# A change to a kernel

A Trainium2 kernel in raw Bass. Each change is traced through the code before it is run; then its result is given, and at the end why.

## The inputs

From the reference program:

~~~python
kernel_name = 'mk_audio_tower_d1_tok_audfeat1024_r4_b59509'
~~~

The reference program's inputs, by name, type and shape:

~~~text
x: float32 [64, 1, 750]
L0_tok_w1: float32 [32, 1, 15]
L0_tok_b1: float32 [32]
L0_tok_w2: float32 [64, 32, 7]
L0_tok_b2: float32 [64]
L0_tok_w3: float32 [256, 64, 9]
L0_tok_b3: float32 [256]
L0_tok_w4: float32 [256, 8, 3]
L0_tok_b4: float32 [256]
L0_tok_w5: float32 [256, 256, 1]
L0_tok_b5: float32 [256]
L0_tok_rope_freqs: float32 [8]
L0_tok_norm_w: float32 [256]
L0_attn_w_qkv: float32 [256, 3072]
L0_attn_w_out: float32 [1024, 256]
L0_attn_b_out: float32 [256]
L0_attn_ln_gamma: float32 [256]
L0_attn_ln_beta: float32 [256]
L0_ffn_Wg: float32 [256, 8]
L0_ffn_W1: float32 [8, 256, 512]
L0_ffn_W2: float32 [8, 512, 256]
~~~

## The kernel

This version passes the check below. Parts that the changes do not touch are left out, as marked.

~~~python
from contextlib import ExitStack
import concourse.bass as bass
from concourse import mybir
F32 = mybir.dt.float32
F32R = mybir.dt.float32r
BF16 = mybir.dt.bfloat16
ALU = mybir.AluOpType
ACT = mybir.ActivationFunctionType
AX = mybir.AxisListType
P = 128
CLIPS = 64
FRAMES = 5
DIM = 256
KC = DIM // P
# ... lines 15 to 17 left out
EXPERTS, HIDDEN = 8, 512
HK = HIDDEN // P
# ... lines 20 to 23 left out
STACKS = -(-GROUPS // Q4)
SLOTS = STACKS * P
# ... lines 26 to 42 left out
BANK = 512
# ... lines 44 to 46 left out
PAIR_COUNT = HC // 2
UNITS = STACKS * PAIR_COUNT
# ... lines 49 to 56 left out
TURN_BANK = (0, 0, 5)
ORDER = ((0, 0), (0, 1), (0, 2), (1, 0), (1, 1), (1, 2), (2, 0), (2, 1), (3, 0), (3, 1), (2, 2), (3, 2))
UP_BANK = (1, 2, 3, 0)
ACC_BANK = (4, 6)
SHARE_BANK = (7, 5)
FINAL_BANK = (1, 2, 3)
REAL = CLIPS * FRAMES
# ... lines 64 to 70 stand in the diff
PIECE = ECOLS // PIECES
SCALE = float(HEAD_DIM) ** -0.5
PI = 3.14159265358979
TWO_PI_HI, TWO_PI_MID, TWO_PI_LO = 6.28125, 1.9353071693331003e-03, 1.025271e-11
ROUNDER = 12582912.0
LN_EPS, RMS_EPS, ATT_EPS, TOP_EPS = 1e-5, 1e-8, 1e-6, 1e-8
COL_B1, COL_B2, COL_B3, COL_B4, COL_FRAME, COL_FREQ, COL_PHASE, COL_SIGN, SMALL = 0, 1, 2, 4, 6, 7, 39, 71, 103
# ... lines 78 to 81 left out
def build(nc, xw, small, w2, w3, w45, rows, consts, w_qkv, w_out, W1, W2, out):
    with ExitStack() as ctx:
        def sb(name, shape, dt=F32, life=ctx):
            return life.enter_context(nc.sbuf_tensor(name, shape, dt))
        def sem(name):
            return ctx.enter_context(nc.semaphore(name))
# ... lines 88 to 136 left out
        table = sb("table", [P, 32])
        x5 = sb("x5", [P, STACKS, DIM])
        ropa = sb("ropa", [P, STACKS, DIM])
        ropb = sb("ropb", [P, STACKS, DIM])
        h = sb("h", [P, STACKS, DIM])
        xn = sb("xn", [P, STACKS, DIM])
        power = sb("power", [P, STACKS])
# ... lines 144 to 149 stand in the diff
        xT_lo = sb("xT_lo", [P, KC, SLOTS], F32R)
        hb = sb("hb", [P, STACKS, DIM])
        cos_n, sin_n = hb[:, 0, :], hb[:, 1, :]
        bout_hi = hb[:, 2, :].bitcast(F32R)
        prob = sb("prob", [P, DEPTH, Q4 * 2, 32])
        probT = sb("probT", [P, DEPTH, Q4 * 2, 32])
        smax = sb("smax", [P, DEPTH, Q4 * 2])
        ssum = sb("ssum", [P, DEPTH, Q4 * 2])
        gate_hi = sb("gate_hi", [P, KC, EXPERTS], F32R)
        gate_lo = sb("gate_lo", [P, KC, EXPERTS], F32R)
# ... lines 160 to 173 left out
        ps = ctx.enter_context(nc.psum_tensor("ps", [P, 8, BANK], F32))
# ... lines 175 to 180 left out
        pad_zero, edge_zero = sem("pad_zero"), sem("edge_zero")
        table_n, eps_ready = sem("table_n"), sem("eps_ready")
        const_ready, prob_zero = sem("const_ready"), sem("prob_zero")
        conv1_mm, conv1_act = sem("conv1_mm"), sem("conv1_act")
        conv2_mm, conv2_act = sem("conv2_mm"), sem("conv2_act")
        conv3_mm, conv3_act = sem("conv3_mm"), sem("conv3_act")
        conv4_mm, conv4_act = sem("conv4_mm"), sem("conv4_act")
# ... lines 188 to 193 stand in the diff
        stat_ready = [None] + [sem(f"stat_ready{i}") for i in range(1, 4)]
        mv_ready = [None] + [sem(f"mv_ready{i}") for i in range(1, 4)]
        h_ready = sem("h_ready")
        xn_ready, xT_mm, xT_high, xT_low = sem("xn_ready"), sem("xT_mm"), sem("xT_high"), sem("xT_low")
        raw_low_pool = sem("raw_low_pool")
        qkv_high, qkv_low, qkv_low_pool = sem("qkv_high"), sem("qkv_low"), sem("qkv_low_pool")
        proj_mm, proj_out = sem("proj_mm"), sem("proj_out")
# ... lines 201 to 207 left out
        gate_mm, g_step, g_exp, den_ready = sem("gate_mm"), sem("g_step"), sem("g_exp"), sem("den_ready")
# ... lines 209 to 213 left out
        spread_mm, share_out = sem("spread_mm"), sem("share_out")
        acc_out, final_mm, final_dve, final_act = sem("acc_out"), sem("final_mm"), sem("final_dve"), sem("final_act")
        stored, stored_act = sem("stored"), sem("stored_act")
        def v(s, *halves):
            return ("project", [("v", s, half) for half in halves])
        def qk(p, first=0, end=4):
            return ("project", [(kind, hc) for hc in (2 * p, 2 * p + 1) for kind in "qk"][first:end])
# ... lines 221 to 227 stand in the diff
        first_unit = [ORDER.index((0, s)) for s in range(STACKS)]
        last_unit = [ORDER.index((PAIR_COUNT - 1, s)) for s in range(STACKS)]
        items = [it for what, some in plan if what == "project" for it in some]
        item_at = {it: i for i, it in enumerate(items)}
        def proj_bank(i):
            last = i - (len(items) - len(LAST_PROJ_BANK))
            return LAST_PROJ_BANK[last] if last >= 0 else PROJ_BANK + i % PROJ_BANKS
# ... lines 235 to 238 left out
        def slot_free(engine, it):
            p = it[1] // 2
            if p >= 2:
                engine.wait_ge(score_mm, max(u for u in range(UNITS) if ORDER[u][0] == p - 2) + 1)
        piece_order = [4, 5, 0, 2, 1, 3]
        def piece_of(it):
            if it[0] == "v":
# ... lines 246 to 255 stand in the diff
                late_after[e] += [(e + 2, 2), (e + 2, 3)]
            if e >= 2 and e + 3 < EXPERTS:
                late_after[e] += [(e + 4, 0), (e + 4, 1)]
        def late_with(n):
            some, m = late_after[n // HK], n % HK + len(late_after[n // HK]) - HK
            return some[m:m + 1] if m >= 0 else []
        split_order = [it for some in (*split_after.values(), *late_first.values(), *late_after.values()) for it in some]
        def for_pool(j, piece):
            return (j, piece) not in by_dve
        high_at = {it: i + 1 for i, it in enumerate(split_order)}
        low_at = {it: sum(for_pool(*o) == for_pool(*it) for o in split_order[:i + 1])
# ... lines 267 to 281 left out
        def up_at(n):
            return ps[:, UP_BANK[n % HK], 0:REAL]
        def share_ps(e):
            return ps[:, SHARE_BANK[e % 2], 0:REAL]
        def square_at(n):
            return up_at(n) if n >= AHEAD * HK else relu[:, n, :]
        def parts_ready(pe, e, part):
            for piece in (2 * part, 2 * part + 1):
                pe.wait_ge(raw_high, high_at[e + 1, piece])
                pe.wait_ge(raw_low_pool if for_pool(e + 1, piece) else raw_low, low_at[e + 1, piece])
# ... lines 292 to 294 left out
        def product(pe, dst, pairs, start=True, stop=True):
            for i, ((w_hi, w_lo), (x_hi, x_lo)) in enumerate(pairs):
                pe.matmul(dst, w_hi, x_hi, start=(start and i == 0), stop=False)
                pe.matmul(dst, w_hi, x_lo, start=False, stop=False)
                last = pe.matmul(dst, w_lo, x_hi, start=False, stop=(stop and i == len(pairs) - 1))
            return last
        def product_high(pe, dst, pairs):
            for i, ((w_hi, w_lo), (x_hi, x_lo)) in enumerate(pairs):
                pe.matmul(dst, w_hi, x_hi, start=(i == 0), stop=False)
                pe.matmul(dst, w_hi, x_lo, start=False, stop=False)
        def product_rest(pe, dst, pairs):
            for i, ((w_hi, w_lo), (x_hi, x_lo)) in enumerate(pairs):
                last = pe.matmul(dst, w_lo, x_hi, start=False, stop=(i == len(pairs) - 1))
            return last
# ... lines 309 to 316 left out
        def _(sp):
# ... lines 318 to 324 left out
            def load_qkv(some):
                for i in some:
# ... lines 327 to 337 left out
            for j in range(EXPERTS + 1):
# ... lines 339 to 341 left out
                elif j > RAW_SLOTS:
                    if j == RAW_SLOTS + 1:
                        sp.wait_ge(s_turn, UNITS)
                    for piece in range(PIECES):
                        it = (j - RAW_SLOTS, piece)
                        sp.wait_ge(raw_high, high_at[it])
                        sp.wait_ge(raw_low_pool if for_pool(*it) else raw_low, low_at[it])
# ... lines 349 to 364 left out
        def _(pe):
            def keep_warm(n, bank, columns=BANK):
                for _ in range(n):
                    pe.matmul(ps[:, bank, 0:columns], zeros[:, 0:P], zeros[:, 0:columns], start=True, stop=True)
            pe.wait_ge(zeros_ready, 1)
            keep_warm(WARM[0], 7)
# ... lines 371 to 380 left out
            def bias(s):
                pe.matmul(ps[:, CONV5_BANK[s], 0:DIM], ones_s[:], b5_s[:], start=True, stop=False)
            keep_warm(WARM[1], 6)
# ... lines 384 to 397 left out
            bias(2)
# ... lines 399 to 419 left out
            for s in (0, 1):
                bias(s)
            pe.wait_ge(conv4_act, KC)
            for s in range(STACKS):
                for k in range(KC):
                    mm = pe.matmul(ps[:, CONV5_BANK[s], 0:DIM], h4[:, k, P * s:P * (s + 1)], w5_s[:, k, :],
# ... lines 426 to 432 stand in the diff
            def split_ready(n):
                pe.wait_ge(xT_high, n)
                pe.wait_ge(xT_low, n)
            def copied(i):
                pe.wait_ge(proj_out, i + 1)
                if items[i][0] == "k":
                    pe.wait_ge(k_rest, k_count(i))
            def project(some):
                for it in some:
                    i = item_at[it]
                    piece = piece_order.index(piece_of(it)) + 1
                    pe.wait_ge(qkv_high, piece)
                    pe.wait_ge(qkv_low, piece)
# ... lines 446 to 449 left out
                    if it[0] == "v":
                        _, s, half = it
                        at = 2 * INNER + half * BANK
                        pairs = [((xT_hi[:, k, P * s:P * (s + 1)], xT_lo[:, k, P * s:P * (s + 1)]),
                                  (qkv_hi[:, k, at:at + BANK], qkv_lo[:, k, at:at + BANK])) for k in range(KC)]
                        pe.wait_ge(xT_high, s + 1)
                        product_high(pe, ps[:, bank, :], pairs)
                        pe.wait_ge(xT_low, s + 1)
                        mm = product_rest(pe, ps[:, bank, :], pairs)
                    else:
                        at = (0 if it[0] == "q" else INNER) + it[1] * P
                        mm = product(pe, ps[:, bank, 0:TOK],
                                     [((qkv_hi[:, k, at:at + P], qkv_lo[:, k, at:at + P]),
                                       (moving(xT_hi, k), moving(xT_lo, k))) for k in range(KC)])
# ... lines 464 to 500 left out
            def out_project(u):
                s, p, quads = unit_of(u)
                dst = ps[:, OUT_BANK[s], 0:DIM]
                if u == first_unit[s]:
                    if s == 0:
                        pe.wait_ge(wout_ready, PIECES)
                        pe.wait_ge(bout_ready, 4)
                    copied(max(i for i in range(len(items)) if proj_bank(i) == OUT_BANK[s]))
                    pe.matmul(dst, ones_rl[:], bout_rl[:], start=True, stop=False)
                pe.wait_ge(att_high, u + 1)
                pe.wait_ge(att_low, u + 1)
                a = slice(P * s, P * (s + 1))
                mm = product(pe, dst, [((att_hi[:, hc, a], att_lo[:, hc, a]), (wout_hi[:, hc, :], wout_lo[:, hc, :]))
                                       for hc in (2 * p, 2 * p + 1)], start=False, stop=(u == last_unit[s]))
                if u == last_unit[s]:
                    mm.then_inc(out_mm, 1)
            pe.wait_ge(ld_consts, 16)
            keep_warm(WARM[2], 6)
            turn(0, 0, 0)
            keep_warm(WARM[3], 6)
            def fill(steps):
                for what, arg in steps:
                    if what == "turn 1":
                        turn(0, arg, arg)
                    elif what == "out":
                        out_project(arg)
                    else:
                        if arg[0][0] != "v":
                            split_ready(STACKS)
                        project(arg)
            fill(before_units)
            for u in range(UNITS):
                scores(u)
                fill(fill_a[u])
# ... lines 535 to 541 stand in the diff
                    pe.wait_ge(out_read, 1)
                at, real = TILE * s, min(TILE, REAL - TILE * s)
                whole, rest = divmod(real, GT)
                for m in range(KC):
                    dst, src = ps[:, ACC_BANK[m], :], h[:, s, P * m:P * (m + 1)]
                    if s == 0:
                        pe.matmul(dst[:, 0:REAL], zeros[:, 0:P], zeros[:, 0:REAL], start=True, stop=False)
                    pe.matmul(dst[:, at:at + GT * whole], src, ident_s.rearrange("p (g t) -> p g t", t=32)[:, 0:whole, 0:GT],
                              start=False, stop=False, skip_group_check=True)
# ... lines 551 to 565 stand in the diff
                for m in some:
                    n = HK * e + m
                    if HK <= n <= AHEAD * HK + HK - 1:
                        pe.wait_ge(relu_out, n - HK + 1)
                    elif n >= HK:
                        pe.wait_ge(hid_low, n - HK + 1)
                    pairs = []
                    for k in range(KC):
                        at = k * HIDDEN + P * m
                        pairs.append(((exp_hi[:, slot, at:at + P], exp_lo[:, slot, at:at + P]),
                                      (xT_hi[:, k, first:end], xT_lo[:, k, first:end])))
# ... lines 577 to 587 stand in the diff
                    mm = pe.transpose(ps[0:2 * EXPERTS, SHARE_BANK[1], TILE * s:TILE * (s + 1)],
                                      croot_rl[0:TILE, s, :].bitcast(F32), ident_s[0:TILE, 0:TILE])
                mm.then_inc(root_turned, 1)
            def spread(e):
                pe.wait_ge(spread_ready, 1)
                if e == 0:
                    pe.wait_ge(sel_ready, 1)
# ... lines 595 to 599 left out
            def down(e, m, some=range(HK)):
# ... lines 601 to 603 left out
                for k in some:
# ... lines 605 to 610 left out
                    dst = ps[:, ACC_BANK[m], 0:REAL]
# ... lines 612 to 615 left out
                    if k == HK - 1:
                        mm.then_inc(down_mm, 1)
            def turn_out(m):
                pe.wait_ge(acc_out, m + 1)
                for i in range(STACKS):
                    n = min(P, REAL - P * i)
                    mm = pe.transpose(ps[0:n, FINAL_BANK[i], P * m:P * (m + 1)], acc_s[:, m, P * i:P * i + n], ident_s)
# ... lines 623 to 640 stand in the diff
            turn_roots()
            up(1, range(2, HK))
            spread(0)
            spread(1)
            up(2)
            down(0, 0)
            down(0, 1)
            spread(2)
            for e in range(1, EXPERTS - 1):
                down(e, 0)
                down(e, 1)
                if e + 2 < EXPERTS:
                    spread(e + 2)
                    up(e + 2)
# ... lines 655 to 660 left out
        def _(act):
# ... lines 662 to 667 left out
            for r in range(SETS):
# ... lines 669 to 675 left out
                if edge:
                    rows_, e = edge
                    act.activation(h1[rows_, at + e:at + e + CLIPS], ps[rows_, r, e:e + CLIPS], ACT.Gelu, bias=b1[rows_, :])
                act.activation(h1[:, at + lo:at + hi], ps[:, r, lo:hi], ACT.Gelu, bias=b1).then_inc(conv1_act, 1)
            act.wait_ge(pad_zero, 1)
            for c, (q0, q1) in enumerate(C2_PAIRS):
                act.wait_ge(conv2_mm, c + 1)
                at = PAD3 // 2 + q0
                act.activation(h2[:, at:at + q1 - q0, :].rearrange("p a b -> p (a b)"), ps[:, CONV2_BANK[c], 0:CLIPS * (q1 - q0)],
                               ACT.Gelu, bias=small_s[:, COL_B2:COL_B2 + 1]).then_inc(conv2_act, 1)
            act.wait_ge(angle, 8)
            act.activation(table[:], ang[:, 5, :], ACT.Sin).then_inc(sines, 1)
            for m in range(KC):
                act.wait_ge(conv3_mm, m + 1)
                act.activation(h3[:, m, 1:1 + FRAMES, :].rearrange("p a b -> p (a b)"), ps[:, 2 + m, 0:FRAMES * CLIPS],
                               ACT.Gelu, bias=small_s[:, COL_B3 + m:COL_B3 + m + 1]).then_inc(conv3_act, 1)
            act.wait_ge(pad_zero, 3)
            for m in range(KC):
                act.wait_ge(conv4_mm, m + 1)
                bias = small_s[:, COL_B4 + m:COL_B4 + m + 1]
# ... lines 696 to 698 left out
                act.activation(dst[:, 0:FULL_GROUPS, 0:GT].rearrange("p g (b t) -> p g b t", t=FRAMES),
                               src[:, 0:full, :].rearrange("p (g b) t -> p g b t", b=GROUP_CLIPS), ACT.Gelu, bias=bias)
                act.activation(dst[:, FULL_GROUPS, 0:REST_CLIPS * FRAMES].rearrange("p (b t) -> p b t", t=FRAMES),
                               src[:, full:CLIPS, :], ACT.Gelu, bias=bias).then_inc(conv4_act, 1)
# ... lines 703 to 708 left out
            def scaled(s):
                act.wait_ge(root[0], s + 1)
                act.wait_ge(rope_y, s + 1)
                act.activation(h[:, s, :], ropa[:, s, :], ACT.Copy, scale=rstd[:, 0, s:s + 1]).then_inc(h_ready, 1)
            def turned(n, s, bank):
                act.wait_ge(xT_mm, STACKS * n + s + 1)
                act.activation(turned_to(xT_hi, n, s), turned_ps(n, s, bank), ACT.Copy).then_inc(xT_high, 1)
            def copy_out(some):
                for it in some:
# ... lines 718 to 735 left out
            def exponentials(u):
                act.wait_ge(s_shift, u + 1)
                e = prob[:, u % DEPTH, :, 0:GT]
                act.activation(e, e, ACT.Exp, scale=SCALE).then_inc(s_exp, 1)
            def attended(u):
                act.wait_ge(pv_mm, u + 1)
                if u == 0:
                    act.wait_ge(att_zero, 1)
                dst, src = att_copy(att_hi, u)
                act.activation(dst, src, ACT.Copy).then_inc(att_high, 1)
            def split(j, piece):
                act.wait_ge(ld_raw[j % RAW_SLOTS], 32 * (j // RAW_SLOTS + 1))
                if j <= SPLIT_SLOTS:
                    act.wait_ge(proj_mm, len(items))
                elif piece < PIECES // 2:
                    act.wait_ge(up_mm, HK * (j - SPLIT_SLOTS))
                else:
                    act.wait_ge(down_mm, down_done(j - SPLIT_SLOTS - 1))
                a = slice(PIECE * piece, PIECE * (piece + 1))
                dst = exp_hi[:, (j - 1) % SPLIT_SLOTS, :]
                act.activation(dst[:, a], raw[:, j % RAW_SLOTS, a], ACT.Copy).then_inc(raw_high, 1)
            def follow(steps):
                for what, arg in steps:
                    if what == "project":
                        copy_out(arg)
                    elif what == "turn 1":
                        turned(0, arg, arg)
            turned(0, 0, 0)
            follow(before_units)
            for s in range(STACKS):
                scaled(s)
            for u in range(UNITS):
                exponentials(u)
                follow(fill_a[u])
# ... lines 770 to 779 stand in the diff
            act.activation(ghalf[0:TILE], logit[0:TILE], ACT.Exp, scale=0.5).then_inc(g_exp, 1)
            for n in range(AHEAD * HK):
                act.wait_ge(up_mm, n + 1)
                act.activation(relu[:, n, :], up_at(n), ACT.Relu).then_inc(relu_out, 1)
                for it in late_first.get(n, []):
                    split(*it)
            for e in range(EXPERTS):
                for m in range(HK):
# ... lines 788 to 793 left out
                    for it in late_with(n):
                        split(*it)
            for m in range(KC):
                act.wait_ge(down_mm, down_done(EXPERTS - 1) - KC + m + 1)
                act.activation(acc_s[:, m, :], ps[:, ACC_BANK[m], 0:REAL], ACT.Copy).then_inc(acc_out, 1)
# ... lines 799 to 803 left out
        def _(pool):
# ... lines 805 to 817 left out
            def inverse_root(kind, s, src, scale, eps):
                pool.tensor_scalar(var[:, kind, s:s + 1], src, scale, eps, ALU.mult, ALU.add).then_inc(rstd_var, 1)
                n_root[0] += 1
                pool.wait_ge(rstd_var, n_root[0])
                pool.tensor_tensor(rstd[:, kind, s:s + 1], var[:, kind, s:s + 1], power[:, 0:1], ALU.pow)\
                    .then_inc(root[kind], 1)
            def rms_root(s):
                inverse_root(0, s, ssq[:, s:s + 1], 1.0 / DIM, RMS_EPS)
            def joint_root(s):
                pool.wait_ge(squares, s + 1)
                pool.tensor_scalar(ssq[:, STACKS + s:STACKS + s + 1], ssq[:, s:s + 1], LN_EPS / DIM, LN_EPS * RMS_EPS,
                                   ALU.mult, ALU.add).then_inc(eps_ready, 1)
                pool.wait_ge(mv_ready[1], s + 1)
                pool.wait_ge(eps_ready, s + 1)
                pool.tensor_tensor(var[:, 1, s:s + 1], mv[:, 0, s, 1:2], ssq[:, STACKS + s:STACKS + s + 1], ALU.add)\
# ... lines 833 to 835 left out
                pool.tensor_tensor(rstd[:, 1, s:s + 1], var[:, 1, s:s + 1], power[:, 0:1], ALU.pow).then_inc(root[1], 1)
            def ln_root(kind, s):
                pool.wait_ge(mv_ready[kind], s + 1)
                inverse_root(kind, s, mv[:, kind - 1, s, 1:2], 1.0, ATT_EPS if kind == 2 else LN_EPS)
# ... lines 840 to 865 left out
            for s in range(STACKS):
                pool.tensor_tensor(hb[:, s, :], h[:, s, :], rows_s[:, ROW_BETA, :], ALU.add).then_inc(hb_ready, 1)
            def normed(u):
                pool.wait_ge(s_inv, u + 1)
                e = prob[:, u % DEPTH, :, 0:GT]
                pool.tensor_tensor(e, e, ssum[:, u % DEPTH, :, None].broadcast_to([P, Q4 * 2, GT]), ALU.mult)\
                    .then_inc(s_norm, 1)
            def split(j, piece):
                a = slice(PIECE * piece, PIECE * (piece + 1))
                slot = (j - 1) % SPLIT_SLOTS
                pool.wait_ge(raw_high, high_at[j, piece])
                pool.tensor_tensor(exp_lo[:, slot, a], raw[:, j % RAW_SLOTS, a], exp_hi[:, slot, a].bitcast(F32),
                                   ALU.subtract).then_inc(raw_low_pool, 1)
            def split_out(piece):
                a = slice(PIECE * piece, PIECE * (piece + 1))
# ... lines 881 to 883 left out
                pool.wait_ge(wout_high, piece + 1)
                pool.tensor_tensor(lo[:, a], raw[:, 0, a], hi[:, a].bitcast(F32), ALU.subtract).then_inc(wout_ready, 1)
            for u in range(UNITS):
                normed(u)
                if u < PIECES:
                    split_out(u)
# ... lines 890 to 906 stand in the diff
                for j, piece in late_after[e]:
                    split(j, piece)
        @block.vector
        def _(dve):
            dve.memset(zeros[:], 0.0).then_inc(zeros_ready, 1)
            edge = CLIPS * (BLOCKS - 1)
# ... lines 913 to 923 left out
            angle_step(dve.tensor_scalar(ang[:, 0, :], small_s[:, COL_FREQ:COL_FREQ + 32],
                                         small_s[:, COL_FRAME:COL_FRAME + 1], None, ALU.mult))
            angle_step(dve.tensor_tensor(ang[:, 1, :], ang[:, 0, :], phase, ALU.add))
            angle_step(dve.tensor_scalar(ang[:, 2, :], ang[:, 1, :], 1.0 / (2 * PI), ROUNDER, ALU.mult, ALU.add))
            angle_step(dve.tensor_scalar(ang[:, 2, :], ang[:, 2, :], ROUNDER, None, ALU.subtract))
            angle_step(dve.scalar_tensor_tensor(out=ang[:, 3, :], in0=ang[:, 2, :], scalar=-TWO_PI_HI, in1=ang[:, 0, :],
                                                op0=ALU.mult, op1=ALU.add))
            angle_step(dve.scalar_tensor_tensor(out=ang[:, 4, :], in0=ang[:, 2, :], scalar=-TWO_PI_MID, in1=ang[:, 3, :],
                                                op0=ALU.mult, op1=ALU.add))
            angle_step(dve.tensor_tensor(ang[:, 3, :], ang[:, 4, :], phase, ALU.add))
# ... lines 934 to 948 left out
            dve.tensor_tensor(table[:], table[:], small_s[:, COL_SIGN:COL_SIGN + 32], ALU.mult).then_inc(table_ready, 1)
            dve.wait_ge(table_ready, 1)
            dve.wait_ge(ld_norm, 16)
            for part, at in ((cos_n, 0), (sin_n, 16)):
                dve.tensor_tensor(part.rearrange("p (h d) -> p h d", d=16), table[:, None, at:at + 16].broadcast_to([P, 16, 16]),
                                  rows_s[:, ROW_NORM, :].rearrange("p (h d) -> p h d", d=16), ALU.mult).then_inc(table_n, 1)
# ... lines 955 to 958 left out
            def rope_products(s):
# ... lines 960 to 962 left out
                dve.tensor_tensor(ropa[:, s, :], x5[:, s, :], cos_n, ALU.mult).then_inc(rope_part, 1)
                x, b, sn = (v[:].rearrange("p (h d) -> p h d", d=16) for v in (x5[:, s, :], ropb[:, s, :], sin_n))
                for i in range(2):
                    dve.tensor_tensor(b[:, :, i::2], x[:, :, 1 - i::2], sn[:, :, i::2], ALU.mult).then_inc(rope_part, 1)
            def rope_sum(s):
                dve.wait_ge(rope_part, 3 * (s + 1))
                dve.tensor_tensor(ropa[:, s, :], ropa[:, s, :], ropb[:, s, :], ALU.add).then_inc(rope_y, 1)
            def moments(kind, s, src, ready, count):
# ... lines 971 to 973 left out
                dve.bn_aggr(mv[:, kind - 1, s, :], stats[:, s, :]).then_inc(mv_ready[kind], 1)
            def normalize(kind, s):
                src = ropa if kind == 1 else h
                dve.wait_ge(root[kind], s + 1)
                dve.wait_ge(mv_ready[kind], s + 1)
                dve.tensor_scalar(xn[:, s, :], src[:, s, :], mv[:, kind - 1, s, 0:1], rstd[:, kind, s:s + 1],
                                  ALU.subtract, ALU.mult).then_inc(xn_ready, 1)
            def turned(n, s, bank):
                dve.wait_ge(xT_high, STACKS * n + s + 1)
                dve.tensor_tensor(turned_to(xT_lo, n, s), turned_ps(n, s, bank), turned_to(xT_hi, n, s).bitcast(F32),
                                  ALU.subtract).then_inc(xT_low, 1)
# ... lines 985 to 988 left out
            normalize(1, 0)
            rope_sum(1)
            moments(1, 1, ropa, rope_y, 2)
            turned(0, 0, 0)
            rope_products(2)
            normalize(1, 1)
            rope_sum(2)
            moments(1, 2, ropa, rope_y, 3)
            turned(0, 1, 1)
            normalize(1, 2)
            turned(0, 2, 2)
# ... lines 1000 to 1002 left out
            def k_copy(steps):
                for it in (it for what, some in steps if what == "project" for it in some if it[0] == "k"):
# ... lines 1005 to 1016 left out
            dve.tensor_copy(gate_hi[:], gate_s).then_inc(gate_split, 1)
            dve.wait_ge(gate_split, 1)
            dve.tensor_tensor(gate_lo[:], gate_s, gate_hi[:].bitcast(F32), ALU.subtract).then_inc(gate_split, 1)
# ... lines 1020 to 1032 left out
            def sums(u):
                dve.wait_ge(s_exp, u + 1)
                dve.tensor_reduce(ssum[:, u % DEPTH], prob[:, u % DEPTH, :, 0:GT], AX.X, ALU.add).then_inc(s_sum, 1)
# ... lines 1036 to 1044 left out
            def attended(u):
                dve.wait_ge(att_high, u + 1)
                (dst, src), (hi, _) = att_copy(att_lo, u), att_copy(att_hi, u)
                dve.tensor_tensor(dst, src, hi.bitcast(F32), ALU.subtract).then_inc(att_low, 1)
            def split(j, piece):
                dve.wait_ge(raw_high, high_at[j, piece])
                a = slice(PIECE * piece, PIECE * (piece + 1))
                dst, hi = exp_lo[:, (j - 1) % SPLIT_SLOTS, :], exp_hi[:, (j - 1) % SPLIT_SLOTS, :]
                dve.tensor_tensor(dst[:, a], raw[:, j % RAW_SLOTS, a], hi[:, a].bitcast(F32), ALU.subtract)\
                   .then_inc(raw_low, 1)
            def out_stats(s):
                if s == 0:
                    dve.wait_ge(ld_rows, 16)
                dve.wait_ge(out_mm, s + 1)
                dve.bn_stats(stats[:, s, :], ps[:, OUT_BANK[s], 0:DIM]).then_inc(stat_ready[2], 1)
            def out_mean(s):
                dve.wait_ge(stat_ready[2], s + 1)
                dve.bn_aggr(mv[:, 1, s, :], stats[:, s, :]).then_inc(mv_ready[2], 1)
            def centred(s):
                dve.wait_ge(mv_ready[2], s + 1)
                dve.scalar_tensor_tensor(out=ropa[:, s, :], in0=ps[:, OUT_BANK[s], 0:DIM], scalar=mv[:, 1, s, 0:1],
                                         in1=rows_s[:, ROW_GAMMA, :], op0=ALU.subtract, op1=ALU.mult).then_inc(out_read, 1)
            def residual(s):
                dve.wait_ge(out_read, s + 1)
                dve.wait_ge(root[2], s + 1)
                dve.wait_ge(hb_ready, s + 1)
                dve.scalar_tensor_tensor(out=h[:, s, :], in0=ropa[:, s, :], scalar=rstd[:, 2, s:s + 1],
                                         in1=hb[:, s, :], op0=ALU.mult, op1=ALU.add).then_inc(h_ready, 1)
# ... lines 1073 to 1112 stand in the diff
            def gate():
                n_gate = [0]
                def step(ins):
                    n_gate[0] += 1
                    ins.then_inc(g_step, 1)
                    dve.wait_ge(g_step, n_gate[0])
                def wide(x):
                    return x[0:TILE, :, None].broadcast_to([TILE, STACKS, EXPERTS])
                logits = ps[0:TILE, SHARE_BANK[0], 0:STACKS * EXPERTS].rearrange("p (s e) -> p s e", s=STACKS)
                exps = gprob[0:TILE, :, 0:EXPERTS]
                dve.wait_ge(gate_mm, STACKS)
                step(dve.tensor_reduce(gmax[0:TILE], logits, AX.X, ALU.max))
                step(dve.tensor_tensor(logit[0:TILE], logits, wide(gmax), ALU.subtract))
                dve.wait_ge(g_exp, 1)
                for s in range(STACKS):
                    dve.max(gtop[0:TILE, s, :], gprob[0:TILE, s, 0:EXPERTS])
                step(dve.tensor_reduce(gsum[0:TILE], exps, AX.X, ALU.add))
                step(dve.scalar_tensor_tensor(out=gden[0:TILE, 1, :], in0=gsum[0:TILE], scalar=TOP_EPS,
                                              in1=gtop[0:TILE, :, 0], op0=ALU.mult, op1=ALU.add))
                dve.tensor_tensor(gden[0:TILE, 0, :], gden[0:TILE, 1, :], gtop[0:TILE, :, 1], ALU.add).then_inc(den_ready, 1)
                step(dve.tensor_copy(gfind[0:TILE, :, 0:2], gtop[0:TILE, :, 0:2]))
                for s in range(STACKS - 1):
                    dve.match_replace(gleft[0:TILE, s, :], gfind[0:TILE, s, :], gprob[0:TILE, s, :], -2.0)
                step(dve.match_replace(gleft[0:TILE, STACKS - 1, :], gfind[0:TILE, STACKS - 1, :],
                                       gprob[0:TILE, STACKS - 1, :], -2.0))
                dve.wait_ge(g_exp, 2)
                step(dve.scalar_tensor_tensor(out=ghalf[0:TILE], in0=gleft[0:TILE, :, 0:EXPERTS], scalar=-1.5,
                                              in1=ghalf[0:TILE], op0=ALU.is_lt, op1=ALU.mult))
                dve.wait_ge(root_ready, 1)
                step(dve.tensor_tensor(croot[0:TILE], ghalf[0:TILE],
                                       gden[0:TILE, 1, :, None].broadcast_to([TILE, STACKS, EXPERTS]), ALU.mult))
            def rise(n):
                if n < AHEAD * HK:
                    dve.wait_ge(relu_out, n + 1)
                    dve.wait_ge(spread_mm, n // HK + 1)
                    dve.tensor_tensor(relu[:, n, :], share_ps(n // HK), relu[:, n, :], ALU.mult).then_inc(relu_done, 1)
# ... lines 1149 to 1158 left out
                dve.scalar_tensor_tensor(out=relu[:, n % (2 * HK), :], in0=up_at(n), scalar=0.0, in1=share[:, e % 2, :],
                                         op0=ALU.max, op1=ALU.mult).then_inc(relu_done, 1)
            def low_part(n):
                dve.wait_ge(sq_done, n + 1)
                dve.wait_ge(hid_high, n + 1)
                if n >= 2 * HK:
                    dve.wait_ge(down_mm, down_done(n // HK - 2))
                dve.tensor_tensor(hid_lo[:, n % (2 * HK), :], square_at(n), hid_hi[:, n % (2 * HK), :].bitcast(F32),
                                  ALU.subtract).then_inc(hid_low, 1)
            gate()
            dve.tensor_copy(croot_rl[0:TILE, :, 0:EXPERTS], croot[0:TILE]).then_inc(root_split, 1)
# ... lines 1170 to 1183 stand in the diff
                low_part(n)
                rise(n + 2)
                low_part(n + 1)
                rise(n + 3)
                low_part(n + 2)
                low_part(n + 3)
            for i in (0, 2):
# ... lines 1191 to 1194 left out
def kernel(**inputs):
# ... lines 1196 to 1203 left out
    before = S1 * (PER - 1) + PAD1
# ... lines 1205 to 1245 left out
    gate = a["L0_ffn_Wg"].reshape(KC, P, EXPERTS).transpose(1, 0, 2).reshape(P, -1)
    pick = np.zeros((P, EXPERTS), f)
    pick[:2 * EXPERTS] = np.tile(np.eye(EXPERTS, dtype=f), (2, 1))
    arrays["consts"] = np.concatenate([np.eye(P, dtype=f), mask_q, mask_k, gate, pick], 1)
# ... lines 1250 to 1261 left out
~~~

## The check

Each version is built for the chip and then run in the instruction-level simulator with its race detector on. The run must end, and the outputs must be finite and agree with the reference within bounds. A version can fail by a data race, a semaphore race, a deadlock, NaN or inf, wrong values, a read of memory that it has not written, or a refusal by the build. The simulator fills memory that was never written with NaN and refuses most reads of bytes that still belong to an earlier tile.

## Change 1, to the kernel above

~~~diff
--- before.py
+++ after.py
@@ -64,7 +64,7 @@
 TILE = GT * Q4
 AHEAD = 2
 WARM = (6, 5, 9, 2)
-TAIL_WARM = (2, 4, 2, 2)
+TAIL_WARM = (3, 2, 1)
 RAW_SLOTS, SPLIT_SLOTS = 4, 3
 ECOLS = KC * HIDDEN + HK * DIM
 PIECES = 4
@@ -144,6 +144,7 @@
         ssq = sb("ssq", [P, 2 * STACKS])
         var = sb("var", [P, 4, STACKS])
         rstd = sb("rstd", [P, 4, STACKS])
+        shifted = sb("shifted", [P, STACKS])
         stats = sb("stats", [P, STACKS, 6])
         mv = sb("mv", [P, 3, STACKS, 2])
         xT_hi = sb("xT_hi", [P, KC, SLOTS], F32R)
@@ -188,6 +189,7 @@
         conv5_mm, conv5_act = sem("conv5_mm"), sem("conv5_act")
         angle, sines, table_ready = sem("angle"), sem("sines"), sem("table_ready")
         gate_split, zeros_ready = sem("gate_split"), sem("zeros_ready")
+        mean_turned, shift_ready, xn_act = sem("mean_turned"), sem("shift_ready"), sem("xn_act")
         rope_part, rope_y = sem("rope_part"), sem("rope_y")
         squares, rstd_var = sem("squares"), sem("rstd_var")
         root = [sem(f"root{i}") for i in range(4)]
@@ -221,7 +223,7 @@
         before_units = [v(0, 0), ("turn 1", 1), v(0, 1), v(1, 0), ("turn 1", 2), v(1, 1), qk(0), v(2, 0)]
         fill_a = {0: [qk(1, 0, 1)], 1: [qk(1, 1, 3)], 2: [qk(1, 3, 4), v(2, 1)], 3: [qk(2, 0, 2)], 4: [qk(2, 2, 4)],
                   5: [qk(3, 0, 1), ("out", 0)], 6: [qk(3, 1, 3)], 7: [qk(3, 3, 4), ("out", 3)], 8: [("out", 1), ("out", 4)],
-                  9: [("out", 2), ("out", 6)], 10: [("out", 5), ("out", 7)], 11: [("out", 8)]}
+                  9: [("out", 2), ("out", 6)], 10: [("out", 5), ("out", 8)], 11: [("out", 7)]}
         fill_b = {u: [] for u in range(UNITS)}
         fill_b[UNITS - 1] = [("out", 9)]
         plan = before_units + [it for u in range(UNITS) for it in (*fill_a[u], *fill_b[u])]
@@ -246,10 +248,10 @@
                 return 4 + it[2]
             return (0 if it[0] == "q" else 2) + it[1] // 4
         split_after = {u: [] for u in range(UNITS)}
-        split_after[7], split_after[8], split_after[9] = [(1, 0), (1, 1)], [(2, 0), (2, 1), (3, 0)], [(1, 2), (1, 3), (3, 1)]
-        split_after[10], split_after[11] = [(2, 2), (2, 3)], [(3, 2), (3, 3)]
+        split_after[7], split_after[8], split_after[9] = [(1, 0), (1, 1)], [(2, 0), (2, 1)], [(3, 0), (1, 2)]
+        split_after[10], split_after[11] = [(3, 1), (2, 2)], [(1, 3), (2, 3), (3, 2), (3, 3)]
         late_first = {4: [(4, 0)], 5: [(4, 1)], 7: [(5, 0), (5, 1)]}
-        by_dve = [(1, 0), (2, 0), (3, 1), (2, 2), (2, 3), (5, 0)]
+        by_dve = [(3, 1), (2, 2), (2, 3), (5, 0)]
         late_after = {e: [] for e in range(EXPERTS)}
         for e in range(1, EXPERTS - 1):
             if e + 1 >= SPLIT_SLOTS:
@@ -426,7 +428,10 @@
                                    start=False, stop=(k == KC - 1))
                 mm.then_inc(conv5_mm, 1)
             def turn(n, s, bank):
-                pe.wait_ge(xn_ready, STACKS * n + s + 1)
+                if n == 1 and s < STACKS - 1:
+                    pe.wait_ge(xn_act, s + 1)
+                else:
+                    pe.wait_ge(xn_ready, s + 1 if n == 0 else STACKS + 1)
                 for k in range(KC):
                     mm = pe.transpose(ps[:, bank, P * k:P * (k + 1)], xn[:, s, P * k:P * (k + 1)], ident_s)
                 mm.then_inc(xT_mm, 1)
@@ -535,7 +540,6 @@
                 if u >= 1:
                     pv(u - 1)
                 fill(fill_b[u])
-            keep_warm(TAIL_WARM[0], ACC_BANK[0])
             def add_residual(s):
                 pe.wait_ge(h_ready, STACKS + s + 1)
                 if s == 0:
@@ -551,15 +555,15 @@
                     if rest:
                         pe.matmul(dst[:, at + GT * whole:at + real], src, ident_s[:, 32 * whole:32 * whole + rest],
                                   start=False, stop=False, skip_group_check=True)
+            out_project(UNITS - 2)
             pv(UNITS - 1)
-            out_project(UNITS - 2)
+            keep_warm(TAIL_WARM[0], ACC_BANK[0])
+            out_project(UNITS - 1)
             add_residual(0)
-            out_project(UNITS - 1)
             add_residual(1)
             turn(1, 0, TURN_BANK[0])
             pe.wait_ge(out_read, 2)
             keep_warm(TAIL_WARM[1], SHARE_BANK[0])
-            split_ready(STACKS + 1)
             def up(e, some=range(HK), first=0, end=REAL):
                 parts_ready(pe, e, 0)
                 slot = e % SPLIT_SLOTS
@@ -577,11 +581,16 @@
                     mm = product(pe, ps[:, UP_BANK[m], first:end], pairs)
                     if end == REAL:
                         mm.then_inc(up_mm, 1)
-            def gate(s):
+            def gate_pairs(s):
                 a = slice(TILE * s, TILE * (s + 1))
-                product(pe, ps[0:TILE, SHARE_BANK[0], EXPERTS * s:EXPERTS * (s + 1)],
-                        [((xT_hi[:, k, a], xT_lo[:, k, a]), (gate_hi[:, k, :], gate_lo[:, k, :]))
-                         for k in range(KC)]).then_inc(gate_mm, 1)
+                return (ps[0:TILE, SHARE_BANK[0], EXPERTS * s:EXPERTS * (s + 1)],
+                        [((xT_hi[:, k, a], xT_lo[:, k, a]), (gate_hi[:, k, :], gate_lo[:, k, :])) for k in range(KC)])
+            def gate_high(s):
+                pe.wait_ge(xT_high, STACKS + s + 1)
+                product_high(pe, *gate_pairs(s))
+            def gate_rest(s):
+                pe.wait_ge(xT_low, STACKS + s + 1)
+                product_rest(pe, *gate_pairs(s)).then_inc(gate_mm, 1)
             def turn_roots():
                 pe.wait_ge(root_split, 2)
                 for s in range(STACKS):
@@ -623,18 +632,18 @@
                     if m == KC - 1:
                         mm.then_inc(final_mm, 1)
             pe.wait_ge(gate_split, 2)
-            gate(0)
-            up(0, range(0, 1), 0, TILE)
+            gate_high(0)
+            add_residual(2)
+            gate_rest(0)
+            turn(1, 1, TURN_BANK[1])
             keep_warm(TAIL_WARM[2], UP_BANK[2])
-            turn(1, 1, TURN_BANK[1])
-            add_residual(2)
-            keep_warm(TAIL_WARM[3], UP_BANK[2])
             pe.wait_ge(out_read, STACKS)
             turn(1, 2, TURN_BANK[2])
-            split_ready(STACKS + 2)
-            gate(1)
-            split_ready(STACKS + 3)
-            gate(2)
+            gate_high(1)
+            up(0, range(0, 1), 0, TILE)
+            gate_rest(1)
+            gate_high(2)
+            gate_rest(2)
             up(0, range(0, 1), TILE, REAL)
             up(0, range(1, HK))
             up(1, range(0, 2))
@@ -770,10 +779,17 @@
                 if u >= 1:
                     attended(u - 1)
                 follow(fill_b[u])
+                if u == UNITS - 1:
+                    attended(u)
                 for j, piece in split_after[u]:
                     split(j, piece)
-            attended(UNITS - 1)
+            def normalized(s):
+                act.wait_ge(shift_ready, s + 1)
+                act.activation(xn[:, s, :], h[:, s, :], ACT.Identity, bias=shifted[:, s:s + 1], scale=rstd[:, 3, s:s + 1])\
+                   .then_inc(xn_act, 1)
             for s in range(STACKS):
+                if s < STACKS - 1:
+                    normalized(s)
                 turned(1, s, TURN_BANK[s])
             act.wait_ge(g_step, 2)
             act.activation(gprob[0:TILE, :, 0:EXPERTS], logit[0:TILE], ACT.Exp).then_inc(g_exp, 1)
@@ -890,17 +906,24 @@
                 for j, piece in split_after[u - 1] if 8 <= u <= 10 else []:
                     if for_pool(j, piece):
                         split(j, piece)
+            def shift_by_mean(s):
+                pool.wait_ge(mv_ready[3], s + 1)
+                pool.tensor_scalar(var[:, 0, s:s + 1], mv[:, 2, s, 0:1], -1.0, 0.0, ALU.mult, ALU.add).then_inc(mean_turned, 1)
+                ln_root(3, s)
+                pool.wait_ge(mean_turned, s + 1)
+                pool.wait_ge(root[3], s + 1)
+                pool.tensor_tensor(shifted[:, s:s + 1], var[:, 0, s:s + 1], rstd[:, 3, s:s + 1], ALU.mult).then_inc(shift_ready, 1)
             ln_root(2, 0)
             ln_root(2, 1)
-            ln_root(3, 0)
-            ln_root(3, 1)
+            shift_by_mean(0)
             ln_root(2, 2)
+            shift_by_mean(1)
             ln_root(3, 2)
             pool.wait_ge(den_ready, 1)
             pool.tensor_tensor(gden[0:TILE, 1, :], gden[0:TILE, 0, :], power[0:TILE, 0:1].broadcast_to([TILE, STACKS]), ALU.pow)\
                 .then_inc(root_ready, 1)
             pool.wait_ge(root_split, 2)
-            for j, piece in (it for some in (split_after[11], *late_first.values()) for it in some):
+            for j, piece in (it for some in (*(split_after[u] for u in (10, 11)), *late_first.values()) for it in some):
                 if for_pool(j, piece):
                     split(j, piece)
             for e in range(EXPERTS):
@@ -1073,40 +1096,37 @@
             def residual_moments(s):
                 moments(3, s, h, h_ready, STACKS + s + 1)
             for u in range(UNITS):
+                if u >= 9:
+                    attended(u - 2)
                 top(u)
                 shift(u)
                 if u >= 1:
                     turn_probs(u - 1)
-                if u >= 2:
+                if 2 <= u < 9:
                     attended(u - 2)
-                if u == UNITS - 1:
-                    out_stats(0)
                 sums(u)
                 inverse(u)
                 k_copy(fill_a[u])
-                for j, piece in split_after[u - 1] if 8 <= u <= 10 else []:
-                    if not for_pool(j, piece):
-                        split(j, piece)
-            out_mean(0)
+                if u == UNITS - 2:
+                    out_stats(0)
+                    out_mean(0)
             centred(0)
+            attended(UNITS - 2)
             turn_probs(UNITS - 1)
-            attended(UNITS - 2)
             out_stats(1)
             out_mean(1)
+            centred(1)
             residual(0)
+            attended(UNITS - 1)
             residual_moments(0)
-            centred(1)
-            attended(UNITS - 1)
             residual(1)
-            residual_moments(1)
-            normalize(3, 0)
             out_stats(2)
             out_mean(2)
             centred(2)
-            turned(1, 0, TURN_BANK[0])
+            residual_moments(1)
             residual(2)
             residual_moments(2)
-            normalize(3, 1)
+            turned(1, 0, TURN_BANK[0])
             normalize(3, 2)
             turned(1, 1, TURN_BANK[1])
             turned(1, 2, TURN_BANK[2])
@@ -1170,14 +1190,13 @@
             dve.wait_ge(root_split, 1)
             dve.tensor_tensor(croot_rl[0:TILE, :, EXPERTS:], croot[0:TILE],
                               croot_rl[0:TILE, :, 0:EXPERTS].bitcast(F32), ALU.subtract).then_inc(root_split, 1)
-            for j, piece in split_after[10]:
-                split(j, piece)
+            for j, piece in (*split_after[10], *split_after[11]):
+                if (j, piece) in by_dve[:2]:
+                    split(j, piece)
             dve.wait_ge(root_turned, 1)
             dve.tensor_copy(spread_in[0:2 * EXPERTS, 0:REAL], ps[0:2 * EXPERTS, SHARE_BANK[1], 0:REAL]).then_inc(spread_ready, 1)
-            for some in late_first.values():
-                for j, piece in some:
-                    if not for_pool(j, piece):
-                        split(j, piece)
+            for j, piece in by_dve[2:]:
+                split(j, piece)
             for n in range(0, HK * EXPERTS, HK):
                 rise(n)
                 rise(n + 1)
~~~

### Trace

1. Hunks in order.
   - `TAIL_WARM` shrinks to three entries.
   - `shifted` [P, 3] and the semaphores `mean_turned`, `shift_ready`, `xn_act` are new.
   - `fill_a[10]` and `fill_a[11]` swap out units 7 and 8.
   - `split_after` and `by_dve` are redistributed.
   - `turn` waits on `xn_act` for n=1, s<2.
   - On PE the tail is reordered and `gate` is cut into `gate_high`/`gate_rest` (bank 7).
   - On ACT, `attended(11)` enters the loop, and `normalized(0)`, `normalized(1)` write `xn`.
   - On Pool, `shift_by_mean` uses `var[:,0,s]`.
   - On DVE, `attended` moves for u>=9, `out_stats(0)`/`out_mean(0)` move to u=10, the tail is reordered, and splits move later.

2. Out-project order. By `ORDER`, s=0 owns units 0,3,6,8; s=1 owns 1,4,7,9; s=2 owns 2,5,10,11. Issue order is 0, 3, 1, 4, 2, 6, 5, 8, 7, 9, 10, 11. Each `last_unit` (8, 9, 11) comes after its siblings, so `out_mm` counts s=0,1,2 in order.

3. Does out 8 in PE trip 10 deadlock? It needs `att_low` 9, which is DVE `attended(8)`, first in trip u=10. That needs `att_high` 9 from ACT trip 9, after `pv(8)` in PE trip 9. Nothing there needs DVE trip 10. `out_stats(0)` at the end of u=10 needs `out_mm` 1, supplied by that same out 8. Out 9 in `fill_b[11]` needs `attended(9)`, at the head of u=11, fed by `pv(9)` in PE trip 10. The sequence of `attended` calls is 0..6, 7 (u=9), 8, 9, then 10 and 11 after the loop: none lost, none doubled.

4. Tail. PE: out 10, `pv(11)`, warm, out 11, `add_residual(0)`. Out 10 waits for `att_low` 11; DVE runs `centred(0)`, `attended(10)`, then `turn_probs(11)`, so `pv(11)` follows. ACT trip 11 does `attended(10)` before `attended(11)`, and `exponentials(11)` precedes both. Out 11 needs `attended(11)`, which DVE reaches after `residual(0)`; that needs `root[2]` 1, from Pool after `out_mean(0)`. `out_stats(2)` follows `attended(11)`, so out 11 is reachable. No cycle.

5. Does the moved `keep_warm(TAIL_WARM[0], ACC_BANK[0])` clobber bank 4 after `pv(11)`? The pv and score banks are not printed. The old order let `add_residual(0)` open bank 4 after `pv(11)` without `att_low` 12, since the old DVE ran `residual(0)` before `attended(11)`; and the old warm ran with `pv(10)` unread. So the passing kernel could not have held the result of `pv(10)` or `pv(11)` there. A score bank is also covered: out 10's `att_low` 11 comes after DVE's `shift(11)`. Bank 6 is opened only after `out_read` 1.

6. Pool order: `ln_root(2,0)`, `ln_root(2,1)`, `shift_by_mean(0)`, `ln_root(2,2)`, `shift_by_mean(1)`, `ln_root(3,2)`. DVE supplies `mv_ready[2]` 1 and 2, `mv_ready[3]` 1, `mv_ready[2]` 3, `mv_ready[3]` 2, then `residual(2)` waits for `root[2]` 3, which needs only the first four. `shift_by_mean(1)` needs `residual_moments(1)`, issued before `residual(2)`. `root[3]` reaches 3 for `normalize(3, 2)`.

7. `shifted`: `var[:,0,s]` = -mean, guarded by `mean_turned` s+1; `rstd[:,3,s]` by `root[3]` s+1; the product increments `shift_ready`. The old contents of `var[:,0,s]` were consumed on Pool by the kind-0 root, whose `root[0]` ACT waits on before `h_ready`. `mv[:,2,s,0:1]` matches the `kind - 1` write of `moments(3, ...)`.

8. `normalized(s)` computes rstd*h - mean*rstd; the Trainium skill gives ACTIVATE as func(scale*in + bias), with [128,1] pointer operands allowed. ACT has no direct `h_ready` wait; `shift_ready` carries `mv_ready[3]`, which follows DVE's read of the finished `h`. The old `xn` readers are PE transposes, and ACT passed `xT_mm` for them in `turned(0, ...)`. `xn_act` counts 1, 2; `xn_ready` reaches 3+1, exactly what `turn(1, 2)` asks. Identity's table presence is covered by the skill's filler functions.

9. Bank 0 holds both `turn(1,0)` and `turn(1,1)`; the removed `split_ready(STACKS+1)` guarded it. Now `gate_high(0)` waits `xT_high` 4 and `gate_rest(0)` waits `xT_low` 4, both before `turn(1, 1)`. `turn(1, 2)` keeps `out_read` 3 for bank 5. The first `turn(1,0)` follows out 11's `att_low` 12 and `xn_act` 1, hence DVE's `attended(11)`.

10. Split gate groups in bank 7: could an intervening start clear the open partial sum? Between `gate_high(0)` and `gate_rest(0)` only `add_residual(2)` runs, into banks 4 and 6. Between `gate_high(1)` and its rest, `up` writes bank 1. `gate_high(2)` starts after `gate_rest(1)` closes. A start clears written-bits, not data, so finished columns stay. DVE reads after `gate_mm` 3.

11. Can `gate_rest(0)` stall? DVE `turned(1,0)` comes after `residual_moments(2)`, and PE's intervening `add_residual(2)` needs `h_ready` 6, from the earlier `residual(2)`. `normalize(3,2)` precedes `turned(1,1)`; it needs no PE step. `up(0, ..., 0, TILE)` reads stack 0 only, after both parts are counted; the rest follows `xT_high`/`xT_low` 6.

12. Split counts. `split_order` is (1,0),(1,1),(2,0),(2,1),(3,0),(1,2),(3,1),(2,2),(1,3),(2,3),(3,2),(3,3), late ones. ACT follows it. Pool does the first six in trips 8–10, then (1,3),(3,2),(3,3), late. DVE does (3,1),(2,2), then (2,3),(5,0). Each engine's sequence is `split_order` filtered, so `low_at` is right.

13. Do late splits cycle? `up(0)` needs (1,0),(1,1) and `up(1)` needs (2,0),(2,1), all early Pool work. (1,3) follows `root_split` 2, which needs only the gate. `up(2)` needs (3,1), issued before DVE waits on `root_turned`. (5,0) waits for ACT at n=7, with `up_mm` 8 from `up(1)`; its load needs (1,3), already free to run.

14. Weighing: every removed wait has a replacement, and the orders close. The riskiest new access is ACT's write and PE's read of `xn` with `h` guarded only transitively, closed by `act.wait_ge(shift_ready, s + 1)` and `pe.wait_ge(xn_act, s + 1)`. Residual risk lies in unprinted bank constants. The forecast is a pass.

Verdict before the run: it passes the check (chance of passing: 83 in 100).

### Result

The version passed the check. It also gave the right result on a Trainium2 chip.

## Why change 1 passed

A near version failed with a semaphore race:

~~~text
SemaphoreRace: DVE (I-2770) increments semaphore 159:xn_ready from 5 to 6 and is not ordered after PE (I-1116)'s wait for it >= 5, which can be met by Activation (I-2020) (incremented it to 5) and also by this update: on hardware the wait may pass after either.
~~~

From that version to this one:

~~~diff
--- before.py
+++ after.py
@@ -190,5 +190,5 @@
         angle, sines, table_ready = sem("angle"), sem("sines"), sem("table_ready")
         gate_split, zeros_ready = sem("gate_split"), sem("zeros_ready")
-        mean_turned, shift_ready = sem("mean_turned"), sem("shift_ready")
+        mean_turned, shift_ready, xn_act = sem("mean_turned"), sem("shift_ready"), sem("xn_act")
         rope_part, rope_y = sem("rope_part"), sem("rope_y")
         squares, rstd_var = sem("squares"), sem("rstd_var")
@@ -429,5 +429,8 @@
                 mm.then_inc(conv5_mm, 1)
             def turn(n, s, bank):
-                pe.wait_ge(xn_ready, STACKS * n + s + 1)
+                if n == 1 and s < STACKS - 1:
+                    pe.wait_ge(xn_act, s + 1)
+                else:
+                    pe.wait_ge(xn_ready, s + 1 if n == 0 else STACKS + 1)
                 for k in range(KC):
                     mm = pe.transpose(ps[:, bank, P * k:P * (k + 1)], xn[:, s, P * k:P * (k + 1)], ident_s)
@@ -784,5 +787,5 @@
                 act.wait_ge(shift_ready, s + 1)
                 act.activation(xn[:, s, :], h[:, s, :], ACT.Identity, bias=shifted[:, s:s + 1], scale=rstd[:, 3, s:s + 1])\
-                   .then_inc(xn_ready, 1)
+                   .then_inc(xn_act, 1)
             for s in range(STACKS):
                 if s < STACKS - 1:
~~~

The easiest place to break was `turn(1, 1, TURN_BANK[1])`. Its `xn` slice now comes from ACT's `normalized(1)`, while DVE writes stack 2 in `normalize(3, 2)`.

In the near version both engines incremented `xn_ready`. After DVE's first three increments, ACT raised it to 4 and 5 and DVE to 6, and PE's wait for stack 1 was `STACKS * n + s + 1` = 5. `normalize(3, 2)` waits on `root[3]` and `mv_ready[3]`. Neither orders it after ACT's second activation or after PE's wait, so DVE's increment could supply the 5 while `xn[:, 1, :]` still held old data. The message names this: the wait for >= 5 "can be met by" Activation I-2020 "and also by" DVE I-2770.

In this version ACT's `.then_inc(xn_act, 1)` and PE's `pe.wait_ge(xn_act, s + 1)` form a count that only ACT raises, in queue order, to 1 and 2. Only DVE raises `xn_ready`: three times, then to 4, which `turn(1, 2, ...)` awaits as `STACKS + 1`.

The deciding rule comes from the message: no increment left unordered with a wait may be able to meet it in another's place.

The trace in hindsight. Step 8 decided it, by counting `xn_act` 1, 2 and `xn_ready` 3+1; it never asked whether a DVE increment could meet a wait meant for ACT, which is what the separate semaphore prevents. Step 11 is false in "it needs no PE step": `normalize(3, 2)` stands behind `turned(1, 0, TURN_BANK[0])` on DVE, whose `xT_high` 4 follows PE's `turn(1, 0, TURN_BANK[0])`. That transpose is issued earlier, so the conclusion survives. Step 5 rested on an inference about unprinted pv and score banks; the pass settles that for the simulator, and the chip gave the right result too.

To carry over. When a change moves some of a buffer's writes to a second engine, check for each semaphore wait whether the other engine's increment can reach the awaited count first; totals that add up do not show it.
